# A change to a kernel

A Trainium2 kernel in Tile. Each change is traced through the code before it is run; then its result is given, and at the end why.

## The inputs

From the reference program:

~~~python
kernel_name = 'mk_conv_preact_d2_conv_nchw256_7c378b'
~~~

The reference program's inputs, by name, type and shape:

~~~text
x: float32 [2, 256, 64, 64]
L0_conv_gamma: float32 [256]
L0_conv_beta: float32 [256]
L0_conv_W_in: float32 [1024, 256]
L0_conv_conv_w: float32 [512, 1, 4]
L0_conv_conv_b: float32 [512]
L0_conv_W_xp: float32 [48, 512]
L0_conv_W_dt: float32 [512, 16]
L0_conv_b_dt: float32 [512]
L0_conv_A_log: float32 [512, 16]
L0_conv_D: float32 [512]
L0_conv_W_out: float32 [256, 512]
L0_conv_W1: float32 [1024, 256]
L0_conv_b1: float32 [1024]
L0_conv_W2: float32 [256, 1024]
L0_conv_b2: float32 [256]
L1_conv_qkv_w: float32 [768, 256]
L1_conv_qkv_b: float32 [768]
~~~

## The kernel

This version passes the check below. Parts that the changes do not touch are left out, as marked.

~~~python
import heapq
import itertools
import math
from contextlib import ExitStack
import concourse.bass as bass
import concourse.tile as tile
from concourse import mybir
from concourse._compat import with_exitstack
from concourse.masks import make_identity
F32 = mybir.dt.float32
F32R = mybir.dt.float32r
AF = mybir.ActivationFunctionType
ALU = mybir.AluOpType
AX = mybir.AxisListType
PSUM = bass.MemoryType.PSUM
DRAM = bass.MemoryType.DRAM
P = 128
T = 512
GROUP = 8
HEADS = 8
D = 32
QUAD = 4
KG = HEADS * D // P
EPS = 1e-5
def group_norm_scales(nc, small, psum, tag, stats, gmat, eps_t):
    out = []
    for k in range(stats.shape[1]):
        mv = small.tile([P, 2], F32, name="gn_mv")
        nc.vector.bn_aggr(mv, stats[:, k, :, :].rearrange("p a s -> p (a s)"))
        ps = psum.tile([P, T], F32, name="gn_mean_ps", tag=tag)
        nc.tensor.matmul(ps[:, 0:1], lhsT=gmat, rhs=mv[:, 0:1], start=True, stop=True)
        sc = small.tile([P, 2], F32, name="gn_sc", bufs=4)
        nc.vector.tensor_copy(sc[:, 0:1], ps[:, 0:1])
        d = small.tile([P, 1], F32, name="gn_d")
        nc.vector.tensor_sub(d, mv[:, 0:1], sc[:, 0:1])
        e = small.tile([P, 1], F32, name="gn_e")
        nc.vector.scalar_tensor_tensor(e, d, d, mv[:, 1:2], ALU.mult, ALU.add)
        ps2 = psum.tile([P, T], F32, name="gn_var_ps", tag=tag)
        nc.tensor.matmul(ps2[:, 0:1], lhsT=gmat, rhs=e, start=True, stop=True)
        sd = small.tile([P, 1], F32, name="gn_sd")
        nc.scalar.activation(sd, ps2[:, 0:1], AF.Sqrt, bias=eps_t)
        nc.vector.reciprocal(sc[:, 1:2], sd)
        out.append(sc)
    return out
class Slots:
    def __init__(self):
        self.now = 0
        self.waiting = []
    def start(self, slot, gen):
        self.waiting.append([slot, gen])
    def run(self):
        for entry in list(self.waiting):
            if entry[0] <= self.now:
                try:
                    entry[0] = self.now + (next(entry[1]) or 1)
                except StopIteration:
                    self.waiting.remove(entry)
        self.now += 1
class Ring:
    def __init__(self, pool, shape, name, bufs, dtype=F32, free=False):
        self.make = lambda: pool.tile(shape, dtype, name=name, tag=name, bufs=bufs)
        self.bufs, self.free = bufs, free
        self.asked = 0
        self.given = []
class Buf:
    def __init__(self, ring=None, parts=1, tile=None):
        self.ring, self.parts, self.tile = ring, parts, tile
        self.left, self.free, self.given = 0, 0.0, False
    def __getitem__(self, part):
        return (self, part)
class Plan:
    HANDOVER = 0.2
    TABLE = 1.3
    TABLES = {"exp": "natural_log_exp_and_others", "gelu": "gelu_and_others", "silu": "silu_and_others"}
    class Task:
        pass
    def __init__(self, nc):
        self.nc = nc
        self.tasks = []
        self.writer, self.readers = {}, {}
    @staticmethod
    def keys(items):
        for item in items:
            if isinstance(item, Buf):
                for part in range(item.parts):
                    yield item, part
            else:
                yield item
    def add(self, engine, due, cost, emit, reads=(), writes=(), tables=(), lands=0.0):
        if engine == "SP" and due < 32:
            cost = min(cost, 0.8)
        task = Plan.Task()
        task.engine, task.due, task.cost, task.emit = engine, due, cost, emit
        task.tables, task.lands, task.at = tables, lands, len(self.tasks)
        deps = set()
        reads, writes = list(self.keys(reads)), list(self.keys(writes))
        for key in reads:
            deps.add(self.writer.get(key))
        for key in writes:
            deps.add(self.writer.get(key))
            deps.update(self.readers.get(key, ()))
        for key in reads:
            self.readers.setdefault(key, []).append(task)
        for key in writes:
            self.writer[key], self.readers[key] = task, []
        deps -= {None, task}
        task.deps, task.behind = len(deps), []
        task.ready, task.start = 0.0, None
        for dep in deps:
            dep.behind.append(task)
        task.bufs = list({id(b): b for b, _ in reads + writes}.values())
        for buf in task.bufs:
            if buf.ring and not buf.left:
                buf.turn = buf.ring.asked
                buf.ring.asked += 1
            buf.left += 1
        self.tasks.append(task)
    def room(self, task, now):
        for buf in task.bufs:
            ring = buf.ring
            if not ring or buf.given:
                continue
            if not ring.free and len(ring.given) < buf.turn:
                return False
            if len(ring.given) >= ring.bufs:
                old = ring.given[-ring.bufs]
                if old.left or old.free > now:
                    return False
        return True
    def order(self):
        waiting = {}
        for task in self.tasks:
            waiting.setdefault(task.engine, [])
            if not task.deps:
                waiting[task.engine].append(task)
        free = dict.fromkeys(waiting, 0.0)
        times, now = [0.0], 0.0
        table = None
        out = []
        dues = sorted(self.tasks, key=lambda task: task.due)
        oldest = 0
        while len(out) < len(self.tasks):
            now = heapq.heappop(times)
            while times and times[0] <= now:
                heapq.heappop(times)
            for engine, tasks in waiting.items():
                if free[engine] > now:
                    continue
                while dues[oldest].start is not None and oldest + 1 < len(dues):
                    oldest += 1
                best = None
                for task in tasks:
                    if task.ready <= now and task.due <= dues[oldest].due + HORIZON:
                        rank = (task.due + (SWITCH if task.tables and table not in task.tables else 0), task.at)
                        if (best is None or rank < best[0]) and self.room(task, now):
                            best = rank, task
                if best is None:
                    continue
                task = best[1]
                tasks.remove(task)
                out.append(task)
                task.table = None
                end = now + task.cost
                if task.tables and table not in task.tables:
                    table = task.table = task.tables[0]
                    end += self.TABLE
                task.start = now
                free[engine] = end
                done = end + task.lands
                heapq.heappush(times, end)
                heapq.heappush(times, now)
                task.new = [buf for buf in task.bufs if buf.ring and not buf.given]
                for buf in task.new:
                    buf.ring.given.append(buf)
                    buf.given = True
                for buf in task.bufs:
                    buf.left -= 1
                    buf.free = max(buf.free, done + self.HANDOVER)
                    if not buf.left:
                        heapq.heappush(times, buf.free)
                for other in task.behind:
                    other.deps -= 1
                    other.ready = max(other.ready, done + (0 if other.engine == engine else self.HANDOVER))
                    if not other.deps:
                        waiting[other.engine].append(other)
                        heapq.heappush(times, other.ready)
        return out
    def issue(self):
        for task in self.order():
            if task.table:
                self.nc.scalar.preload_act_table_set(self.TABLES[task.table])
            for buf in task.new:
                buf.tile = buf.ring.make()
            task.emit()
SWITCH = 6
HORIZON = 24
QKV = 16
@with_exitstack
def mamba_stage(ctx, tc, xs, stats_out, consts, w, outs, scratch):
    nc = tc.nc
    ident, gmat, lnmat, eps_t = consts
    IMAGES = len(xs)
    C, L = xs[0].shape
    KC = C // P
    NT = L // T
    DI = w["conv_w"].shape[0]
    KD = DI // P
    R = w["W_dtT"].shape[0]
    NP = w["W_xpT"].shape[1]
    N = (NP - R) // 2
    HID = w["W1T"].shape[1]
    KH = HID // P
    TAPS = w["conv_w"].shape[2]
    HALO = TAPS - 1
    NQ = N // QUAD
    PQ = P // QUAD
    LOW = 64
    NS = LOW + NP
    wp = ctx.enter_context(tc.tile_pool(name="l0w", bufs=1))
    sb = ctx.enter_context(tc.tile_pool(name="l0s", bufs=2))
    dr = ctx.enter_context(tc.tile_pool(name="l0d", bufs=2, space=DRAM))
    ps = ctx.enter_context(tc.tile_pool(name="l0ps", bufs=2, space=PSUM))
    def ring(name, bufs, n=1, pool=None, rows=P, dtype=F32, free=False):
        return Ring(pool or sb, [rows, T] if n == 1 else [rows, n, T], name, bufs, dtype, free)
    mm = ring("mm", 3, pool=ps, free=True)
    r_yn, r_u, r_z = ring("yn", 3, KC), ring("u", KD + 1), ring("z", KD)
    r_xm = Ring(sb, [P, HALO + T], "xm", 3)
    r_tmp = ring("tmp", 3, free=True)
    r_lw, r_dt = ring("lw", 2), ring("dt", 2)
    r_dtr, r_dtur = ring("dt_rep", 4, 2), ring("dtu_rep", 4, 2)
    r_b, r_c = ring("b", NQ), ring("c", NQ)
    r_da0, r_da1 = ring("da0", 3), ring("da1", 2, pool=ps)
    r_bn, r_dbu1 = ring("bn", 2, pool=ps), ring("dbu1", 3)
    r_h, r_y = ring("h", 5, 2), ring("y", 1, pool=ps)
    r_proj, r_bc = ring("proj", 2), ring("bc", 1, rows=NP)
    r_hid, r_xb = ring("hid", 1, KH), ring("x_back", 1, KC)
    r_gn = Ring(sb, [P, 8], "gn", 2)
    plan = Plan(nc)
    add = plan.add
    def image_tile(x, t):
        return x.rearrange("(k p) l -> p k l", p=P)[:, :, bass.ts(t, T)]
    stats_in = [wp.tile([P, KC, NT, nc.vector.BN_STATS_DIM], F32, name=f"stats_in{b}") for b in range(IMAGES)]
    stats_bufs = [Buf(parts=KC * NT, tile=s) for s in stats_in + stats_out]
    def first(b, t, due):
        xt = Buf(r_h)
        load = lambda: nc.sync.dma_start(xt.tile, image_tile(xs[b], t))
        stats = lambda k: nc.vector.bn_stats(stats_in[b][:, k, t, :], xt.tile[:, k, :])
        if b == 0:
            xt.tile = r_h.make()
            load()
            for k in range(KC):
                stats(k)
            return
        add("SP", due, 0.8, load, [], [xt], lands=3.0)
        for k in range(KC):
            add("DVE", due, 0.7, lambda k=k: stats(k), [xt], [stats_bufs[b][k * NT + t]])
    with tc.manual_schedule():
        for t in range(NT):
            first(0, t, 0)
    def load_rows(name, src, k):
        t = wp.tile([P, k, src.shape[1]], F32, name=name)
        nc.sync.dma_start(t, src.rearrange("(k p) f -> p k f", p=P))
        return t
    def load_vec(name, src, k):
        t = wp.tile([P, k], F32, name=name)
        nc.sync.dma_start(t, src.rearrange("(k p) -> p k", p=P))
        return t
    gamma = load_vec("gamma", w["gamma"], KC)
    beta = load_vec("beta", w["beta"], KC)
    conv_w = wp.tile([P, KD, TAPS], F32, name="conv_w")
    nc.sync.dma_start(conv_w, w["conv_w"].rearrange("(k p) o t -> p k (o t)", p=P))
    conv_b = load_vec("conv_b", w["conv_b"], KD)
    w_in = load_rows("w_in", w["W_inT"], KC)
    w_xp = load_rows("w_xp", w["W_xpT"], KD)
    b_dt = load_vec("b_dt", w["b_dt"], KD)
    neg_a = wp.tile([P, KD, QUAD, NQ], F32, name="neg_a")
    nc.sync.dma_start(neg_a, w["A_log"].rearrange("p (k j q) -> p k j q", k=KD, j=QUAD))
    w_dt32 = r_yn.make()[:R, 0, :]
    nc.sync.dma_start(w_dt32, w["W_dtT"])
    pick32 = r_yn.make()[:NS, 0, :]
    nc.sync.dma_start(pick32, w["pick"])
    d_vec = load_vec("d_vec", w["D"], KD)
    perm = r_yn.make()[:, 0, 0:P]
    nc.sync.dma_start(perm, w["perm"])
    sum4 = wp.tile([P, PQ], F32, name="sum4")
    nc.sync.dma_start(sum4, w["sum4"])
    b_1 = load_vec("b_1", w["b1"], KH)
    b_2 = load_vec("b_2", w["b2"], KC)
    nc.scalar.activation(neg_a, neg_a, AF.Exp)
    nc.vector.tensor_scalar_mul(neg_a, neg_a, -1.0)
    diag_d = wp.tile([P, KD, P], F32, name="diag_d")
    for k in range(KD):
        nc.vector.tensor_scalar_mul(diag_d[:, k, :], perm, d_vec[:, k : k + 1])
    taps = wp.tile([P, KD, TAPS, P], F32, name="taps")
    for k in range(KD):
        for j in range(TAPS):
            nc.vector.tensor_scalar_mul(taps[:, k, j, :], ident, conv_w[:, k, j : j + 1])
    w_dt = wp.tile([NS, 2, DI], F32R, name="w_dt")
    nc.gpsimd.memset(w_dt.bitcast(F32), 0.0)
    pick = wp.tile([NS, NQ, P], F32R, name="pick")
    for row in (0, LOW):
        rows = slice(row, row + R)
        nc.vector.tensor_copy(w_dt[rows, 0, :], w_dt32)
        nc.vector.tensor_sub(w_dt[rows, 1, :], w_dt32, w_dt[rows, 0, :].bitcast(F32))
    nc.vector.tensor_copy(pick.rearrange("r q p -> r (q p)"), pick32)
    projs = [wp.tile([NS, T], F32R, name=f"proj{i}") for i in range(2)]
    for t in projs:
        nc.gpsimd.memset(t.bitcast(F32), 0.0)
    r_proj.make = itertools.cycle(projs).__next__
    w_out, w_1, w_2 = (
        wp.tile([P, k, C if name != "w_1" else HID], F32, name=name)
        for name, k in (("w_out", KD), ("w_1", KC), ("w_2", KH))
    )
    late_buf = Buf()
    def load_late():
        nc.sync.dma_start(b_qkv, w["qkv_b"].rearrange("(k p) -> p k", p=P))
        for tile_, name in ((w_out, "W_outT"), (w_1, "W1T"), (w_2, "W2T")):
            nc.sync.dma_start(tile_, w[name].rearrange("(k p) f -> p k f", p=P))
    state = wp.tile([P, IMAGES, KD, QUAD, NQ], F32, name="state")
    nc.vector.memset(state, 0.0)
    halo = wp.tile([P, IMAGES, KD, HALO], F32, name="halo")
    nc.vector.memset(halo, 0.0)
    state_buf = Buf(parts=IMAGES * KD * QUAD * NQ, tile=state)
    halo_buf = Buf(parts=IMAGES * KD, tile=halo)
    scales = wp.tile([P, IMAGES + 1, KC, 2], F32, name="scales")
    scales_buf = Buf(parts=(IMAGES + 1) * KC, tile=scales)
    stored = [Buf() for _ in range(IMAGES * NT)]
    b_qkv = wp.tile([P, 3 * KC], F32, name="b_qkv")
    def matmul(out, pairs):
        for i, (lhsT, rhs) in enumerate(pairs):
            nc.tensor.matmul(out, lhsT=lhsT, rhs=rhs, start=(i == 0), stop=(i == len(pairs) - 1))
    def group_norm(b, k, due):
        s = Buf(r_gn)
        p1, p2 = Buf(mm), Buf(mm)
        out = scales_buf[b * KC + k]
        def aggregate():
            nc.vector.bn_aggr(s.tile[:, 0:2], (stats_in + stats_out)[b][:, k, :, :].rearrange("p a s -> p (a s)"))
        def spread():
            nc.vector.tensor_copy(s.tile[:, 2:3], p1.tile[:, 0:1])
            nc.vector.tensor_sub(s.tile[:, 3:4], s.tile[:, 0:1], s.tile[:, 2:3])
            nc.vector.scalar_tensor_tensor(
                s.tile[:, 4:5], s.tile[:, 3:4], s.tile[:, 3:4], s.tile[:, 1:2], ALU.mult, ALU.add
            )
        def root():
            nc.scalar.activation(s.tile[:, 5:6], p2.tile[:, 0:1], AF.Ln, bias=eps_t)
            nc.scalar.activation(scales[:, b, k, 1:2], s.tile[:, 5:6], AF.Exp, scale=-0.5)
        def shift():
            nc.vector.scalar_tensor_tensor(
                scales[:, b, k, 0:1], s.tile[:, 2:3], -1.0, scales[:, b, k, 1:2], ALU.mult, ALU.mult
            )
        add("DVE", due, 0.4, aggregate, [stats_bufs[b][k * NT + t] for t in range(NT)], [s])
        add("PE", due, 0.4, lambda: matmul(p1.tile[:, 0:1], [(gmat, s.tile[:, 0:1])]), [s], [p1])
        add("DVE", due, 0.6, spread, [p1], [s])
        add("PE", due, 0.4, lambda: matmul(p2.tile[:, 0:1], [(gmat, s.tile[:, 4:5])]), [s], [p2])
        add("ACT", due, 0.6, root, [p2], [s, out], ("exp",))
        add("DVE", due, 0.2, shift, [s], [out])
    class Tile:
        pass
    tiles = [Tile() for _ in range(IMAGES * NT)]
    STEPS = KD * NQ * 2
    def front(i):
        b, t = divmod(i, NT)
        d = tiles[i]
        due = i * STEPS
        yn = d.yn = Buf(r_yn, KC)
        def norm(k):
            y = yn.tile[:, k, :]
            nc.scalar.activation(y, y, AF.Identity, bias=scales[:, b, k, 0:1], scale=scales[:, b, k, 1:2])
        add("SP", due - 46, 1.7, lambda: nc.sync.dma_start(yn.tile, image_tile(xs[b], t)), [], [yn], lands=3.3)
        for k in range(KC):
            add("ACT", due - 41, 0.75, lambda k=k: norm(k), [yn[k], scales_buf[b * KC + k]], [yn[k]])
        mean = Buf(mm)
        add("PE", due - 40, 1.8, lambda: matmul(mean.tile, [(lnmat, yn.tile[:, k, :]) for k in range(KC)]), [yn], [mean])
        sq = [Buf(r_tmp) for _ in range(KC)]
        var = Buf(mm)
        for k in range(KC):
            def centre(k=k):
                nc.vector.tensor_sub(yn.tile[:, k, :], yn.tile[:, k, :], mean.tile)
            add("DVE", due - 39, 0.7, centre, [mean], [yn[k]])
            square = lambda k=k: nc.scalar.activation(sq[k].tile, yn.tile[:, k, :], AF.Square)
            add("ACT", due - 38, 0.65, square, [yn[k]], [sq[k], var] if k == 0 else [sq[k]])
        def rstd():
            nc.scalar.activation(var.tile, var.tile, AF.Ln, bias=eps_t)
            nc.scalar.activation(var.tile, var.tile, AF.Exp, scale=-0.5)
        add("PE", due - 37, 1.9, lambda: matmul(var.tile, [(lnmat, s.tile) for s in sq]), sq, [var])
        add("ACT", due - 36, 1.25, rstd, [], [var], ("exp",))
        for k in range(KC):
            def scale(k=k):
                y = yn.tile[:, k, :]
                nc.vector.scalar_tensor_tensor(y, y, gamma[:, k : k + 1], var.tile, ALU.mult, ALU.mult)
            def shift(k=k):
                y = yn.tile[:, k, :]
                nc.scalar.activation(y, y, AF.Identity, bias=beta[:, k : k + 1])
            add("DVE", due - 35, 0.75, scale, [var], [yn[k]])
            add("ACT", due - 34, 0.75, shift, [], [yn[k]])
        d.u = [Buf(r_u) for _ in range(KD)]
        for k in range(KD):
            conv(d, b, k, due - 33 + 4 * k)
        pp, bc = Buf(mm), Buf(r_bc)
        proj = d.proj = Buf(r_proj)
        d.bc = Buf(parts=1)
        def project():
            matmul(pp.tile[:NP, :], [(w_xp[:, k, :], d.u[k].tile) for k in range(KD)])
        def halves():
            nc.vector.tensor_sub(proj.tile[LOW:NS, :], pp.tile[:NP, :], proj.tile[:NP, :].bitcast(F32))
        def store_bc():
            d.bc.tile = dr.tile([2 * N, T], F32, name="bc_dram")
            nc.sync.dma_start(d.bc.tile, bc.tile[R:NP, :])
        add("PE", due - 14, 3.6, project, d.u, [pp, proj, bc])
        add("ACT", due - 13, 0.6, lambda: nc.scalar.copy(proj.tile[:NP, :], pp.tile[:NP, :]), [pp], [proj])
        add("ACT", due - 13, 0.6, lambda: nc.scalar.copy(bc.tile, pp.tile[:NP, :]), [pp], [bc])
        add("SP", due - 12, 0.4, store_bc, [bc], [d.bc], lands=1.6)
        add("DVE", due - 12, 0.7, halves, [pp, proj], [proj])
        d.dt, d.dtu = [None] * KD, [None] * KD
        for k in range(KD):
            softplus(d, k, due - 12 + 3 * k + (4 if k else 0))
    def conv(d, b, k, due):
        px, pc, xm = Buf(mm), Buf(mm), Buf(r_xm, 2)
        h = halo_buf[b * KD + k]
        def project():
            matmul(px.tile, [(w_in[:, c, bass.ts(k, P)], d.yn.tile[:, c, :]) for c in range(KC)])
        def convolve():
            matmul(pc.tile, [(taps[:, k, j, :], xm.tile[:, j : j + T]) for j in range(TAPS)])
        def silu():
            nc.scalar.activation(d.u[k].tile, pc.tile, AF.Silu, bias=conv_b[:, k : k + 1])
        add("PE", due, 1.8, project, [d.yn], [px, xm])
        add("POOL", due, 0.2, lambda: nc.gpsimd.tensor_copy(xm.tile[:, 0:HALO], halo[:, b, k, :]), [h], [xm[0]])
        add("ACT", due + 1, 0.6, lambda: nc.scalar.copy(xm.tile[:, HALO:], px.tile), [px], [xm[1]])
        add("POOL", due + 2, 0.2, lambda: nc.gpsimd.tensor_copy(halo[:, b, k, :], xm.tile[:, T:]), [xm], [h])
        add("PE", due + 2, 3.6, convolve, [xm], [pc, d.u[k]])
        add("ACT", due + 4, 0.6, silu, [pc], [d.u[k]], ("silu",))
    def softplus(d, k, due):
        pd, dt, lw, w1 = Buf(mm), Buf(r_dt), Buf(r_lw), Buf(r_tmp)
        bias = b_dt[:, k : k + 1]
        d.dt[k], d.dtu[k] = Buf(), Buf()
        def exps():
            nc.scalar.activation(dt.tile, pd.tile, AF.Relu, bias=bias)
            nc.scalar.activation(pd.tile, pd.tile, AF.Abs, bias=bias)
            nc.scalar.activation(pd.tile, pd.tile, AF.Exp, scale=-1.0)
        def logs():
            nc.scalar.activation(lw.tile, pd.tile, AF.Ln, bias=1.0)
            nc.scalar.activation(w1.tile, pd.tile, AF.Identity, bias=1.0)
        def rest():
            nc.vector.scalar_tensor_tensor(w1.tile, w1.tile, -1.0, pd.tile, ALU.add, ALU.subtract)
        def store(buf, src, name):
            buf.tile = dr.tile([P, T], F32, name=name, bufs=2 * KD)
            nc.sync.dma_start(buf.tile, src.tile)
        add("PE", due, 0.8, lambda: matmul(pd.tile, [(w_dt[:, i, bass.ts(k, P)], d.proj.tile) for i in range(2)]), [d.proj], [pd, dt, lw])
        add("ACT", due + 1, 1.95, exps, [], [pd, dt], ("exp",))
        add("ACT", due + 1, 1.2, logs, [pd], [lw, w1], ("exp",))
        add("DVE", due + 2, 0.7, rest, [pd], [w1])
        add("POOL", due + 3, 1.27, lambda: nc.gpsimd.tensor_sub(lw.tile, lw.tile, w1.tile), [w1], [lw])
        add("POOL", due + 3, 1.27, lambda: nc.gpsimd.tensor_add(dt.tile, dt.tile, lw.tile), [lw], [dt])
        add("SP", due + 3.5, 0.9, lambda: store(d.dt[k], dt, "dt_dram"), [dt], [d.dt[k]], lands=2.0)
        add("POOL", due + 3.5, 1.27, lambda: nc.gpsimd.tensor_mul(lw.tile, dt.tile, d.u[k].tile), [dt, d.u[k]], [lw])
        add("SP", due + 4, 0.9, lambda: store(d.dtu[k], lw, "dtu_dram"), [lw], [d.dtu[k]], lands=2.0)
    def gate(d, k, due):
        pz, z = Buf(mm), Buf(r_z)
        d.z.append(z)
        def project():
            matmul(pz.tile, [(w_in[:, c, bass.ds(DI + k * P, P)], d.yn.tile[:, c, :]) for c in range(KC)])
        add("PE", due, 1.8, project, [d.yn], [pz, z])
        add("ACT", due + 1, 0.6, lambda: nc.scalar.activation(z.tile, pz.tile, AF.Silu), [pz], [z], ("silu",))
    def back(i):
        b, t = divmod(i, NT)
        d = tiles[i]
        due = (i + 1) * STEPS + 3
        yn = d.yn
        for m in range(KC):
            po = Buf(mm)
            def project(k, po=po, m=m):
                nc.tensor.matmul(
                    po.tile, lhsT=w_out[:, k, bass.ts(m, P)], rhs=d.z[k].tile, start=(k == 0), stop=(k == KD - 1)
                )
            for k in range(0, KD, 2):
                reads = d.z if k == 0 else d.z[k : k + 2]
                add("PE", due + 2 * m, 1.9, lambda k=k, project=project: (project(k), project(k + 1)), reads, [po])
            add(
                "DVE",
                due + 2 * m + 1,
                0.7,
                lambda m=m, po=po: nc.vector.tensor_add(yn.tile[:, m, :], yn.tile[:, m, :], po.tile),
                [po],
                [yn[m]],
            )
        hid = Buf(r_hid, KH)
        xt = Buf(r_xb, KC)
        add("SP", due + 6, 1.7, lambda: nc.sync.dma_start(xt.tile, image_tile(xs[b], t)), [], [xt], lands=3.3)
        for f in range(KH):
            ph = Buf(mm)
            def up(f=f, ph=ph):
                matmul(ph.tile, [(w_1[:, c, bass.ts(f, P)], yn.tile[:, c, :]) for c in range(KC)])
            def gelu(f=f, ph=ph):
                nc.scalar.activation(hid.tile[:, f, :], ph.tile, AF.Gelu, bias=b_1[:, f : f + 1])
            add("PE", due + 5 + 1.5 * f, 1.9, up, [yn], [ph, hid if f == 0 else hid[f]])
            add("ACT", due + 6 + 1.5 * f, 0.7, gelu, [ph], [hid[f]], ("gelu",))
        for m in range(KC):
            acc = Buf(mm)
            def down(f, acc=acc, m=m):
                if f == 0:
                    nc.tensor.matmul(acc.tile, lhsT=ident, rhs=yn.tile[:, m, :], start=True, stop=False)
                for f in (f, f + 1):
                    nc.tensor.matmul(
                        acc.tile, lhsT=w_2[:, f, bass.ts(m, P)], rhs=hid.tile[:, f, :], start=False, stop=(f == KH - 1)
                    )
            for f in range(0, KH, 2):
                reads = [hid, yn[m]] if f == 0 else [hid[f], hid[f + 1]]
                add("PE", due + 19 + 4 * m + f / 2, 2.7 if f == 0 else 1.8, lambda f=f, down=down: down(f), reads, [acc])
            def end(m=m, acc=acc):
                x = xt.tile[:, m, :]
                nc.vector.scalar_tensor_tensor(x, acc.tile, b_2[:, m : m + 1], x, ALU.add, ALU.add)
                nc.vector.bn_stats(stats_out[b][:, m, t, :], x)
            add("DVE", due + 24 + 4 * m, 1.45, end, [acc], [xt[m], stats_bufs[IMAGES + b][m * NT + t]])
        store = lambda: nc.sync.dma_start(image_tile(outs[b], t), xt.tile)
        add("SP", due + 29, 1.7, store, [xt], [stored[b * NT + t]], lands=3.3)
    def qkv(b, t, due):
        hid = Buf(r_hid, KH)
        halves = [hid[5], hid[6]]
        def flat(a, n):
            return hid.tile[:, a : a + n, :].rearrange("p a t -> p (a t)")
        def weights(c, at, n):
            return flat(0, 3)[:, c * 3 * C + at : c * 3 * C + at + n]
        def load_weights(c):
            nc.sync.dma_start(weights(c, 0, 3 * C), w["qkv_wT"][c * P : (c + 1) * P, :])
        def load():
            nc.sync.dma_start(hid.tile[:, 3:5, :], image_tile(outs[b], t))
        def norm(k):
            x = hid.tile[:, 3 + k, :]
            sc = scales[:, IMAGES + b, k, :]
            nc.scalar.activation(x, x, AF.Identity, bias=sc[:, 0:1], scale=sc[:, 1:2])
        add("SP", due, 1.7, load, [stored[b * NT + t]], [hid], lands=3.3)
        for c in range(KC):
            w_parts = [hid[0]] if c == 0 else [hid[1], hid[2]]
            add("SP", due + 1 + c, 1.3, lambda c=c: load_weights(c), [], w_parts, lands=3.0)
        for k in range(KC):
            add("ACT", due + 2, 0.75, lambda k=k: norm(k), [hid[3 + k], scales_buf[(IMAGES + b) * KC + k]], [hid[3 + k]])
        for n, (i, m) in enumerate(((1, 0), (1, 1), (0, 0), (0, 1))):
            pm = Buf(mm)
            def project(i=i, m=m, pm=pm):
                matmul(pm.tile, [(weights(c, i * C + m * P, P), hid.tile[:, 3 + c, :]) for c in range(KC)])
            def high(i=i, m=m, pm=pm):
                bias = b_qkv[:, i * KC + m : i * KC + m + 1]
                nc.scalar.activation(hid.tile[:, 5, :].bitcast(F32R), pm.tile, AF.Identity, bias=bias)
            def low(i=i, m=m, pm=pm):
                bias = b_qkv[:, i * KC + m : i * KC + m + 1]
                nc.vector.scalar_tensor_tensor(
                    hid.tile[:, 6, :].bitcast(F32R), pm.tile, bias, hid.tile[:, 5, :], ALU.add, ALU.subtract
                )
            def store(i=i, m=m):
                nc.sync.dma_start(
                    scratch.qk[b * KG + m, i, t].rearrange("s c h t -> (c h) s t"), hid.tile[:, 5:7, :]
                )
# ... lines 553 to 555 left out
            add("DVE", at + 1, 0.7, low, [pm, hid[5]], [hid[6]])
            add("SP", at + 1.5, 1.7, store, halves, [], lands=3.3)
        for j in range(0, T // P, 2):
            pv = Buf(mm)
            def project(j=j, pv=pv):
                for n in range(2):
                    rows = bass.ts(j + n, P)
                    matmul(pv.tile[:, bass.ts(n, C)], [(hid.tile[:, 3 + c, rows], weights(c, 2 * C, C)) for c in range(KC)])
            def store(j=j):
                for g in range(KG):
                    cs = t * (T // P) + j
                    nc.sync.dma_start(
                        scratch.v[b * KG + g, :, cs : cs + 2, :],
                        hid.tile[:, 7, :].rearrange("p (n g c) -> p g n c", n=2, g=KG)[:, g],
                    )
            at = due + 4 + 2.2 * j
            add("PE", at, 1.8, project, [hid[k] for k in range(5)], [pv, hid[7]])
            add("ACT", at + 0.5, 0.7, lambda pv=pv: nc.scalar.copy(hid.tile[:, 7, :], pv.tile), [pv], [hid[7]])
            add("SP", at + 1, 1.0, store, [hid[7]], [], lands=2.5)
    class Step:
        pass
    steps = {}
    def where(g):
        i, r = divmod(g, STEPS)
        k, r = divmod(r, NQ * 2)
        return i, k, r // 2, r % 2 * 2
    def pooled(g):
        return g % 4 != 3
    def load_rep(g, name, src, ring_):
        i, k, _, quarter = where(g)
        rep = Buf(ring_, 2)
        def load():
            rows = src.tile.rearrange("(c j) t -> c (j t)", j=QUAD)[:, quarter * T : (quarter + 2) * T]
            nc.sync.dma_start(rep.tile, rows.unsqueeze(1).to_broadcast([PQ, QUAD, 2 * T]))
        add("SP", g - 7, 1.7, load, [src], [rep], lands=3.3)
        return rep
    def load_row(g, ring_, at):
        i, _, qd, _ = where(g)
        row = Buf(ring_)
        def load():
            src = tiles[i].bc.tile[at + qd * QUAD : at + (qd + 1) * QUAD, :]
            nc.sync.dma_start(row.tile, src.partition_broadcast(PQ))
        add("SP", g - 5, 0.9, load, [tiles[i].bc], [row], lands=3.0)
        return row
    def step(g):
# ... lines 601 to 607 left out
        if k == 0 and quarter == 0:
            d.b.append(load_row(g, r_b, 0))
            d.c.append(load_row(g, r_c, N))
        dt, dtu, rows_b, rows_c = d.dt_rep[quarter], d.dtu_rep[quarter], d.b[qd], d.c[qd]
        states = [((b * KD + k) * QUAD + quarter + j) * NQ + qd for j in range(2)]
# ... lines 613 to 615 left out
        def decay(j):
            scale = neg_a[:, k, quarter + j, qd : qd + 1]
            nc.scalar.activation(da[j].tile, dt.tile[:, j, :], AF.Exp, scale=scale)
        def broadcast_b():
            matmul(bn.tile, [(pick[:, qd, :], d.proj.tile)])
        def times_b(engine, out, j, rows):
            engine.tensor_mul(out.tile, dtu.tile[:, j, :], rows.tile)
        def scan(j):
            dbu = dbu1 if j else bn
            initial = state[:, b, k, quarter + j, qd : qd + 1]
            nc.vector.tensor_tensor_scan(h.tile[:, j, :], da[j].tile, dbu.tile, initial, ALU.mult, ALU.add)
        def keep():
            nc.scalar.copy(state[:, b, k, quarter : quarter + 2, qd : qd + 1], h.tile[:, :, T - 1 : T])
        def times_c():
            nc.gpsimd.tensor_tensor(h.tile, h.tile, rows_c.tile.unsqueeze(1).to_broadcast([P, 2, T]), ALU.mult)
# ... lines 631 to 633 left out
        if pooled(g):
            add("POOL", g - 6, 1.27, lambda: times_b(nc.gpsimd, dbu1, 1, rows_b), [dtu[1], rows_b], [dbu1])
        else:
            add("DVE", g, 0.7, lambda: times_b(nc.vector, dbu1, 1, bn), [dtu[1], bn], [dbu1])
        add("DVE", g, 0.7, lambda: times_b(nc.vector, bn, 0, bn), [dtu[0]], [bn])
# ... lines 639 to 648 left out
        def add_up():
            if qd == 0:
                nc.tensor.matmul(y.tile, lhsT=diag_d[:, k, :], rhs=d.u[k].tile, start=True, stop=False)
            for j in range(QUAD):
                nc.tensor.matmul(
                    y.tile[j * PQ : (j + 1) * PQ, :],
                    lhsT=sum4,
                    rhs=pair[j // 2].h.tile[:, j % 2, :],
                    start=False,
                    stop=(qd == NQ - 1),
                )
        add("PE", g - 3, 1.9 if qd == 0 else 1.1, add_up, [s.h for s in pair] + ([d.u[k]] if qd == 0 else []), [y])
        if qd == NQ - 1:
            add("DVE", g + 2.5, 0.7, lambda: nc.vector.tensor_mul(d.z[k].tile, y.tile, d.z[k].tile), [y], [d.z[k]])
    for b in range(IMAGES):
        for t in range(NT if b else 0):
            first(b, t, -24)
    for b in range(IMAGES):
        for k in range(KC):
            group_norm(b, k, -12 if b else -48)
    add("SP", -20, 2.4, load_late, [], [late_buf], lands=12.0)
    front(0)
    for i, d in enumerate(tiles):
# ... lines 672 to 687 left out
class Scratch:
    def __init__(self, pool, groups, L):
        self.qk = pool.tile([groups, 2, L // T, 2, D, 4, T], F32, name="qk_dram")
        self.v = pool.tile([groups, P, L // P, P], F32, name="v_dram")
        self.x = pool.tile([groups, P, L], F32, name="x_dram")
    def image(self, b):
        return self.x[b * KG : (b + 1) * KG].rearrange("g c t -> (g c) t")
def load_stack(nc, dst, src, which):
    src = src.rearrange("s c h t -> s c (h t)")
    dst = dst.rearrange("p h t -> p (h t)").bitcast(F32)
    for i in range(2):
        if which:
            nc.sync.dma_start(dst[2 * i * D : 2 * (i + 1) * D, :], src.rearrange("s c x -> (s c) x"))
        else:
            for j in range(2):
                nc.sync.dma_start(dst[(2 * i + j) * D : (2 * i + j + 1) * D, :], src[i])
@with_exitstack
def attention_block(ctx, tc, b, stats, consts, w, out, scratch, range_t, prepared):
    nc = tc.nc
    ident, gmat, _, eps_t = consts
    C, L = out.shape
    KC = C // P
    NT = L // T
    NC = L // P
    SCALE = 1.0 / math.sqrt(D)
    x = scratch.image(b)
    wp = ctx.enter_context(tc.tile_pool(name=f"l1w{b}", bufs=1))
    ps_s = ctx.enter_context(tc.tile_pool(name=f"l1pss{b}", bufs=3, space=PSUM))
    ps_2 = ctx.enter_context(tc.tile_pool(name=f"l1ps2{b}", bufs=1, space=PSUM))
    ps_o = ctx.enter_context(tc.tile_pool(name=f"l1pso{b}", bufs=1, space=PSUM))
    b_qkv = wp.tile([P, 3 * KC], F32, name="b_qkv")
    nc.sync.dma_start(b_qkv, w["qkv_b"].rearrange("(k p) -> p k", p=P))
    ones = wp.tile([P, D], F32, name="ones")
    nc.gpsimd.memset(ones, 1.0)
    v = wp.tile([P, NC, C], F32, name="v")
    p2 = ctx.enter_context(tc.tile_pool(name=f"l1p2{b}", bufs=2))
    kp = ctx.enter_context(tc.tile_pool(name=f"l1k{b}", bufs=NT))
    ep = ctx.enter_context(tc.tile_pool(name=f"l1e{b}", bufs=5))
    ec = ctx.enter_context(tc.tile_pool(name=f"l1c{b}", bufs=2))
    keys = {}
    queries = {}
    def load_keys(g, t):
        k = keys[g, t] = (kq if g and t == 0 else kp).tile([P, 4, T], F32R, name="k")
        load_stack(nc, k, scratch.qk[b * KG + g, 1, t], 1)
    def load_queries(i):
        if i < KG * NT:
            g, t = divmod(i, NT)
            q = queries[i] = p2.tile([P, 4, T], F32R, name="q")
            load_stack(nc, q, scratch.qk[b * KG + g, 0, t], 0)
    def s_tile():
        return ps_s.tile([P, 2, T], F32, name="s", tag="s")
    def prepare():
        with tc.tile_pool(name=f"l1p{b}", bufs=2) as pp:
            w_qkv = pp.tile([P, KC, 3 * C], F32, name="w_qkv", bufs=1)
# ... lines 742 to 744 left out
            def load_x(t):
                if t < NT:
                    xn[t] = pp.tile([P, KC, T], F32, name="xn")
                    nc.sync.dma_start(xn[t], x.rearrange("(k p) l -> p k l", p=P)[:, :, bass.ts(t, T)])
            def normalise(t):
                for c in range(KC):
                    nc.vector.tensor_scalar(
                        xn[t][:, c, :], xn[t][:, c, :], gn[c][:, 0:1], gn[c][:, 1:2], ALU.subtract, ALU.mult
                    )
            def project(t, i):
# ... lines 755 to 764 left out
                halves = pp.tile([P, 2, KC, T], F32R, name="halves")
# ... lines 766 to 803 left out
    def load_prepared():
        def load_values(g, t):
            cs = bass.ts(t, T // P)
            nc.sync.dma_start(v[:, cs, g * P : (g + 1) * P], scratch.v[b * KG + g, :, cs, :])
        with tc.manual_schedule():
            load_queries(0)
            for t in range(NT):
                load_keys(0, t)
                load_values(0, t)
            for g in range(1, KG):
                for t in range(NT):
                    load_values(g, t)
    load_prepared() if prepared else prepare()
    p1 = ctx.enter_context(tc.tile_pool(name=f"l1p1{b}", bufs=1))
    p3 = ctx.enter_context(tc.tile_pool(name=f"l1p3{b}", bufs=2))
    kq = ctx.enter_context(tc.tile_pool(name=f"l1kq{b}", bufs=1))
    class Slot:
        pass
    S = KG * NT * NC
    SHARED = [c for c in range(8, NC) if c % 8 in (0, 2, 4, 5, 6)]
    todo = {}
    tiles = {}
    side = Slots()
    def logits(s, half):
# ... lines 828 to 835 left out
        for j in range(2):
            h = 2 * half + j
            nc.tensor.matmul(
                ps[:, j, :], lhsT=keys[i // NT, kt][:, h, kj : kj + P], rhs=queries[i][:, h, :], start=True, stop=True
            )
        todo[s].s.append(ps)
    def exponentials(s, half):
        if half == 0 and s % NC < NC - 1:
            k = place(s % NC)
            first = s % NC == 0 or k == 1 and s % NC > 1
            todo[s].chunk = (todo.pop("chunk", None) or chunk()) if first else todo[s - 1].chunk
            e = todo[s].chunk[:, k // 2, :, :, k % 2]
        else:
            e = ep.tile([P, 2, T], F32, name="e")
        nc.scalar.activation(e, todo[s].s[half], AF.Exp, scale=SCALE)
        todo[s].e.append(e)
    def place(c):
        return c if c < 4 else 1 + (c - 4) % 3
    def chunk():
        return ec.tile([P, 2, 2, T, 2], F32, name="chunk")
    def sum_chunk(s, out):
        terms = todo[s].chunk.rearrange("p q h t k -> p (h t) q k")
        nc.vector.tensor_reduce(out, terms, AX.XY, ALU.add)
    def values(s):
        i, c = divmod(s, NC)
        g = i // NT
        if c == 0:
            tiles[i].po = ps_o.tile([P, T], F32, name="po")
# ... lines 864 to 871 left out
    def add_up(s):
# ... lines 873 to 875 left out
        if c == NC - 2:
            tile_.acc = p1.tile([P, 3, T], F32, name="acc_sb")
# ... lines 878 to 881 left out
        if c == 0:
            tile_.acc_p = p3.tile([P, 2, T], F32, name="acc_p")
# ... lines 884 to 888 left out
        elif c in SHARED:
            if c == SHARED[0]:
                tile_.acc_2 = ps_2.tile([P, T], F32, name="acc_2", tag="a2")
                nc.vector.tensor_copy(tile_.acc_2, eb[:, 0, :])
            else:
                nc.vector.tensor_add(tile_.acc_2, tile_.acc_2, eb[:, 0, :])
            nc.gpsimd.tensor_add(acc_p[:, 1, :], acc_p[:, 1, :], eb[:, 1, :])
        else:
            nc.gpsimd.tensor_add(acc_p, acc_p, eb)
    def finish(i):
# ... lines 899 to 901 left out
        po = p1.tile([P, T], F32, name="po_sb")
# ... lines 903 to 906 left out
        res = p3.tile([P, T], F32, name="res")
        nc.sync.dma_start(res, x[g * P : (g + 1) * P, cols])
        yield 3
        ps = ps_2.tile([P, T], F32, name="sums_ps", tag="a2")
        for h in range(4):
            part = acc[:, h, :] if h < 3 else d.acc_p[:, 1, :]
            nc.tensor.matmul(ps[h * D : (h + 1) * D, :], lhsT=ones, rhs=part, start=True, stop=True)
        yield
        sums = p1.tile([P, T], F32, name="sums")
        nc.vector.tensor_copy(sums, ps)
        yield
        at = b * KG * NT + i
        nc.vector.tensor_reduce(range_t[:, 0, at : at + 1], sums, AX.X, ALU.max)
        yield 2
        r = p1.tile([P, T], F32, name="r")
# ... lines 922 to 957 left out
def out_of_range(ctx, tc, range_t):
    nc = tc.nc
    pool = ctx.enter_context(tc.tile_pool(name="range", bufs=1))
    ps = ctx.enter_context(tc.tile_pool(name="range_ps", bufs=1, space=PSUM))
    all_rows = pool.tile([P, 1], F32, name="all_rows")
    nc.vector.memset(all_rows, 1.0)
    top = pool.tile([P, 2], F32, name="range_top")
    nc.vector.tensor_reduce(top, range_t, AX.X, ALU.max)
    bad = pool.tile([P, 2], F32, name="range_bad")
    nc.vector.tensor_scalar(bad, top, 1e25, None, ALU.is_gt)
    count = ps.tile([1, 2], F32, name="range_count")
    nc.tensor.matmul(count, lhsT=all_rows, rhs=bad, start=True, stop=True)
    flag = pool.tile([1, 1], F32, name="range_flag")
    nc.vector.tensor_reduce(flag, count, AX.X, ALU.max)
    nc.vector.tensor_scalar_min(flag, flag, 1.0)
    flag_i = pool.tile([1, 1], mybir.dt.int32, name="range_flag_i")
# ... lines 974 to 976 left out
def attention_any_range(ctx, tc, consts, w, out, scratch):
# ... lines 978 to 980 left out
    B, C, _ = out.shape
    NT = L // T
    NC = L // P
    SCALE = 1.0 / math.sqrt(D)
    out = out.rearrange("b (g c) t -> (b g) c t", c=P)
    p1 = ctx.enter_context(tc.tile_pool(name="g1", bufs=1))
    p2 = ctx.enter_context(tc.tile_pool(name="g2", bufs=2))
    ps = ctx.enter_context(tc.tile_pool(name="gps", bufs=2, space=PSUM))
    bv = p1.tile([P, B, KG], F32, name="g_bv")
    for b in range(B):
        nc.sync.dma_start(bv[:, b, :], w["qkv_b"][2 * C : 3 * C].rearrange("(g c) -> c g", c=P))
    ones = p1.tile([P, D], F32, name="g_ones")
    nc.vector.memset(ones, 1.0)
    with tc.For_i(0, groups, 1) as g:
        k = p1.tile([P, NT, 4, T], F32R, name="g_k")
        for t in range(NT):
            load_stack(nc, k[:, t], scratch.qk[bass.ds(g, 1), 1, t].rearrange("o s c h t -> (o s) c h t"), 1)
        v = p1.tile([P, NC, P], F32, name="g_v")
        nc.sync.dma_start(v, scratch.v[bass.ds(g, 1)].rearrange("o p s c -> (o p) s c"))
        bias = p1.tile([P, 1], F32, name="g_bias")
        nc.vector.tensor_copy(bias, bv.rearrange("p b g -> p (b g)")[:, bass.ds(g, 1)])
        with tc.For_i(0, NT, 1) as t:
            q = p1.tile([P, 4, T], F32R, name="g_q")
            load_stack(nc, q, scratch.qk[bass.ds(g, 1), 0, bass.ds(t, 1)].rearrange("o n s c h t -> (o n s) c h t"), 0)
            o = p1.tile([P, T], F32, name="g_o")
            x = p1.tile([P, T], F32, name="g_x")
            nc.sync.dma_start(x, scratch.x[bass.ds(g, 1), :, bass.ds(t * T, T)].rearrange("o c t -> (o c) t"))
            for h in range(4):
                def logits(c):
                    s = ps.tile([P, T], F32, name="g_s")
                    nc.tensor.matmul(s, lhsT=k[:, c * P // T, h, c * P % T : c * P % T + P], rhs=q[:, h, :], start=True, stop=True)
                    return s
                top = p1.tile([P, T], F32, name="g_top")
# ... lines 1014 to 1016 left out
                high = ps.tile([P, T], F32, name="g_high")
                for i in range(T // P):
                    tr = ps.tile([P, P], F32, name="g_tr")
                    nc.tensor.transpose(tr, top[:, bass.ts(i, P)], ident)
                    col = p2.tile([P, 1], F32, name="g_col")
                    nc.vector.tensor_reduce(col, tr, AX.X, ALU.max)
                    wide = p2.tile([P, P], F32, name="g_wide")
                    nc.vector.tensor_copy(wide, col.to_broadcast([P, P]))
                    nc.tensor.matmul(high[:, bass.ts(i, P)], lhsT=wide, rhs=ident, start=True, stop=True)
                nc.vector.tensor_copy(top, high)
                po = ps.tile([2 * D, T], F32, name="g_po", bufs=1)
                for c in range(NC):
                    e = p2.tile([P, T], F32, name="g_e")
# ... lines 1030 to 1035 left out
                r = p2.tile([D, T], F32, name="g_r")
# ... lines 1037 to 1041 left out
def conv_preact_kernel(ctx: ExitStack, tc: tile.TileContext, x: bass.AP, w: dict, out: bass.AP):
    nc = tc.nc
    B, C, L = x.shape
    KC = C // P
    NT = L // T
    const = ctx.enter_context(tc.tile_pool(name="const", bufs=1))
    ident = const.tile([P, P], F32, name="ident")
    make_identity(nc, ident)
    gmat = const.tile([P, P], F32, name="gmat")
    nc.sync.dma_start(gmat, w["group_mean"])
    lnmat = const.tile([P, P], F32, name="lnmat")
    nc.vector.memset(lnmat, 1.0 / C)
    eps_t = const.tile([P, 1], F32, name="eps_t")
    nc.vector.memset(eps_t, EPS)
    consts = (ident, gmat, lnmat, eps_t)
    scratch = Scratch(ctx.enter_context(tc.tile_pool(name="scratch", bufs=1, space=DRAM)), B * KG, L)
    range_t = const.tile([P, 2, B * KG * NT], F32, name="range_t")
    stats1 = [const.tile([P, KC, NT, nc.vector.BN_STATS_DIM], F32, name=f"stats1{b}") for b in range(B)]
# ... lines 1060 to 1065 left out
def kernel(**inputs):
    import concourse.bacc as bacc
    import numpy as np
    from concourse.bass_utils import run_bass_kernel_spmd
    given = {n: np.asarray(a) for n, a in inputs.items()}
    B, C, H, W = given["x"].shape
    arrays = {"x": given["x"].reshape(B, C, H * W)}
    for name in ("gamma", "beta", "conv_w", "conv_b", "b_dt", "D", "b1", "b2"):
        arrays[name] = given[f"L0_conv_{name}"]
    for name in ("W_in", "W_xp", "W_dt", "W_out", "W1", "W2"):
        arrays[f"{name}T"] = given[f"L0_conv_{name}"].T
    arrays["qkv_wT"] = given["L1_conv_qkv_w"].T
    arrays["qkv_b"] = given["L1_conv_qkv_b"]
    qkv = np.arange(3 * C).reshape(3 * KG, 4, D)
    qkv[: 2 * KG] = qkv[: 2 * KG].transpose(0, 2, 1).reshape(2 * KG, 4, D)
    for name in ("qkv_wT", "qkv_b"):
        arrays[name] = arrays[name][..., qkv.reshape(-1)]
    arrays["group_mean"] = np.kron(np.eye(P // GROUP), np.ones((GROUP, GROUP))).astype(np.float32) / GROUP
    A_log = given["L0_conv_A_log"]
    R, (DI, N) = given["L0_conv_W_dt"].shape[1], A_log.shape
    arrays["A_log"] = A_log.reshape(-1, P // QUAD, QUAD, N // QUAD, QUAD).transpose(1, 4, 0, 2, 3).reshape(P, -1)
    arrays["sum4"] = np.kron(np.eye(P // QUAD), np.ones((QUAD, 1))).astype(np.float32)
# ... lines 1088 to 1098 left out
    aps = {
        n: nc.dram_tensor(f"in_{n}", a.shape, mybir.dt.from_np(a.dtype), kind="ExternalInput").ap()
        for n, a in arrays.items()
    }
    out = nc.dram_tensor("out", (B, C, H * W), F32, kind="ExternalOutput").ap()
# ... lines 1104 to 1108 left out
~~~

## The check

Each version is built for the chip and then run in the instruction-level simulator with its race detector on. The run must end, and the outputs must be finite and agree with the reference within bounds. A version can fail by a data race, a semaphore race, a deadlock, NaN or inf, wrong values, a read of memory that it has not written, or a refusal by the build. The simulator fills memory that was never written with NaN and refuses most reads of bytes that still belong to an earlier tile. Tile gives a tile its slot at its first write; tiles of one tag take their slots in the order in which the code first writes them, while other ready work may be reordered; a deadlock over slots is found when the kernel is built.

## Change 1, to the kernel above

~~~diff
--- before.py
+++ after.py
@@ -257,6 +257,10 @@
     with tc.manual_schedule():
         for t in range(NT):
             first(0, t, 0)
+        first_yn = Buf(r_yn, KC)
+        first_yn.tile, first_yn.given = r_yn.make(), True
+        r_yn.given.append(first_yn)
+        nc.sync.dma_start(first_yn.tile, image_tile(xs[0], 0))
     def load_rows(name, src, k):
         t = wp.tile([P, k, src.shape[1]], F32, name=name)
         nc.sync.dma_start(t, src.rearrange("(k p) f -> p k f", p=P))
@@ -362,11 +366,12 @@
         b, t = divmod(i, NT)
         d = tiles[i]
         due = i * STEPS
-        yn = d.yn = Buf(r_yn, KC)
+        yn = d.yn = Buf(r_yn, KC) if i else first_yn
         def norm(k):
             y = yn.tile[:, k, :]
             nc.scalar.activation(y, y, AF.Identity, bias=scales[:, b, k, 0:1], scale=scales[:, b, k, 1:2])
-        add("SP", due - 46, 1.7, lambda: nc.sync.dma_start(yn.tile, image_tile(xs[b], t)), [], [yn], lands=3.3)
+        if i:
+            add("SP", due - 46, 1.7, lambda: nc.sync.dma_start(yn.tile, image_tile(xs[b], t)), [], [yn], lands=3.3)
         for k in range(KC):
             add("ACT", due - 41, 0.75, lambda k=k: norm(k), [yn[k], scales_buf[b * KC + k]], [yn[k]])
         mean = Buf(mm)
~~~

### Trace

1. The diff, hunk by hunk.
 - Hunk 1, inside the first `tc.manual_schedule()`: `first_yn` takes a tile from `r_yn` (tag "yn", `bufs` 3, [128, KC, 512] F32, SBUF). It is marked `given`, appended to `r_yn.given` and loaded on SP from image 0, tile 0.
 - Hunk 2, in `front`: for i = 0 `yn` is `first_yn`, and the SP load is added only for i > 0.

2. Who writes the bytes `norm(k)` reads for i = 0? Before, the planned SP task at due -46 wrote them; now the early `nc.sync.dma_start(first_yn.tile, image_tile(xs[0], 0))` does. With i = 0, `divmod(0, NT)` gives b = 0, t = 0, so source and shape match. The Plan has no writer for the key, so `deps` holds only the scales entry. The real wait is Tile's: it tracks the read after the DMA write on the tile. The skill says a DMA's data has landed only at the full count of 16, and Tile generates that wait. Closed by the tile's tracked access.

3. Does the Plan's bookkeeping stay in step? `front(0)` is traced first. The first `add` touching `first_yn` sees `left` 0, so `turn` = 0 and `asked` becomes 1. Then `front(1)` has turn 1, while `len(ring.given)` starts at 1, so `room` does not refuse it. `first_yn.given` is True, so it skips the `room` test and never enters `task.new`; `make` is not called twice. For `front(2)`, turn 2 meets two given. For `front(3)`, `given[-3]` is `first_yn`, and `room` waits for its `left` to reach 0. The counts agree.

4. What else draws from the tag? Setup calls `r_yn.make()` three times: `w_dt32`, `pick32`, `perm`. Before, they filled three slots. Now the first-write order is `first_yn`, `w_dt32`, `pick32`, `perm`: four tiles for three slots. `first_yn` lives until `back(0)`, whose `nc.vector.tensor_add(yn.tile[:, m, :], ...)` and later `up`/`down` still use it.

5. Can `perm` only follow `first_yn`? If slots went strictly round, `perm` would need slot 0. Then `diag_d` needs `perm`, `add_up` needs `diag_d`, `d.z` needs `y`, `back(0)` needs `d.z`, and `first_yn` is freed only after `back(0)`: a cycle. The Plan's own `given[-ring.bufs]` models turns this way, but that is a model in the kernel. Tile's scheduler takes a slot from the free pool at the first write, so any released "yn" tile serves.

6. Are the other two released without `perm`? `w_dt32` is read by `nc.vector.tensor_copy(w_dt[rows, 0, :], w_dt32)` and the `tensor_sub`, rows at 0 and 64. These need its DMA and the GpSimd memset of `w_dt`. `pick32` is read by one copy into `pick`. None reads `perm`, `diag_d` or `taps`. In the code they follow the `diag_d` multiplies on DVE, but this part lies outside `manual_schedule`, so ready copies may be issued ahead of multiplies still lacking `perm`. Then a slot is free, the `perm` DMA is issued, and `diag_d` follows. Under that allocation the cycle does not form.

7. The later trips. `front(1)` is first written after `perm`; the setup tiles are released by DVE work independent of it. `front(2)` takes the other freed slot. `front(3)` gets the slot of `first_yn` after `back(0)`. Lines 672 to 687, with the order of `back` and `front`, are left out.

8. Neighbours on SP: the new DMA follows the `first(0, t)` loads, which cycle through `r_h` with 5 slots and are freed by `bn_stats`. It waits for no slot itself, since no earlier "yn" tile exists. It adds no SBUF, the tag already holding three slots. `xs[0]` is an input with the source shape used before, so the access is legal.

9. Weighing: the data, shapes and Plan counts hold. The riskiest new access is the `perm` DMA, fourth tile of a three-slot tag. It is closed by the two independent releases of `w_dt32` and `pick32` together with free-pool allocation; strict rotation would instead give a slot deadlock at build. The forecast leans to a pass, with that deadlock as the chief alternative.

Verdict before the run: it passes the check (chance of passing: 54 in 100).

### Result

The version passed the check. It also gave the right result on a Trainium2 chip.

## Why change 1 passed

A near version deadlocked:

~~~text
DeadlockException: Deadlock detected!
Tile yn_1272 (needed by I-1273, InstDMACopy from kernel.py::372) is waiting for a slot of tag 'yn' (without tag= or offset=, a tile's tag is its name) of pool 'l0s' (bufs=3); all of that tag's slots are held by yn_124, yn_263, yn_487.
Tile mm_1442 (needed by I-1443, InstMatmult from kernel.py::333) is waiting for a slot of tag 'mm' (without tag= or offset=, a tile's tag is its name) of pool 'l0ps' (bufs=3); all of that tag's slots are held by mm_1403, mm_1419, mm_1426.
If the tiles on a line above must be live at the same time, raise bufs= for their tag or give some of them another tag.
  line 1107, in kernel: with tile.TileContext(nc) as tc:
~~~

From that version to this one:

~~~diff
--- before.py
+++ after.py
@@ -258,5 +258,7 @@
         for t in range(NT):
             first(0, t, 0)
-        first_yn = Buf(parts=KC, tile=r_yn.make())
+        first_yn = Buf(r_yn, KC)
+        first_yn.tile, first_yn.given = r_yn.make(), True
+        r_yn.given.append(first_yn)
         nc.sync.dma_start(first_yn.tile, image_tile(xs[0], 0))
     def load_rows(name, src, k):
~~~

The weak place is the count of live tiles under the tag `yn`, with `bufs` 3. The code decides it: `Plan.room` refuses a new buffer when `len(ring.given) >= ring.bufs` and `old = ring.given[-ring.bufs]` still has `left` or is not yet free.

In this version `Buf(r_yn, KC)` belongs to the ring, and `r_yn.given.append(first_yn)` counts its slot. `front(1)` meets one given buffer and `front(2)` two. `front(3)` meets three, so `given[-3]` is `first_yn`, and its load waits until every task that uses `first_yn`, those of `back(0)` included, has been ordered. The flag `given = True` keeps it out of `task.new`, so `make` does not replace the loaded tile.

The near version used `Buf(parts=KC, tile=r_yn.make())`, which has no ring. The Plan then saw three free slots where only two were left, and could order the load of `front(3)` while `first_yn` was live. The message shows that shape: `yn_1272`, needed by a DMA copy, waits while `yn_124`, `yn_263` and `yn_487` hold all slots. Likely `yn_124` is `first_yn` and `yn_1272` the tile of `front(3)`; the message does not say. The message also reports a wait of `mm_1442` for a slot of tag `mm`; how the two lines join is not shown.

The trace in hindsight. Step 3 decided it: it followed `turn`, `given` and `task.new`, and found that `front(3)` waits on `first_yn` as `given[-3]`. 

Step 9 named the `perm` DMA as the riskiest access, but the near version broke in the ring's count, the matter of step 3. The pass settles the doubt of steps 4 to 6: four early tiles, `first_yn` and the three of setup, in three slots do not deadlock, under this build. Step 6 rested on an assumed reordering of ready copies past the `diag_d` multiplies, and step 7 on the order of `front` and `back`, which is left out.

To carry over. When a tile of a ring is made outside a hand-written planner and planned tasks use it, check that the planner counts its slot as taken, by following the given list up to the first request that finds the ring full.
